# A change to a kernel

A Trainium2 kernel in Tile for eight cores. Each change is traced through the code before it is run; then its result is given, and at the end why.

## The inputs

From the reference program:

~~~python
kernel_name = 'mk_xattn_seq_d1_seqx_r4_c0a098'
~~~

The reference program's inputs, by name, type and shape, before any split over the cores:

~~~text
x: bfloat16 [2, 1024, 256]
ctx_768: bfloat16 [2, 154, 192]
L0_xattn_ln1_g: bfloat16 [256]
L0_xattn_ln1_b: bfloat16 [256]
L0_xattn_ln2_g: bfloat16 [256]
L0_xattn_ln2_b: bfloat16 [256]
L0_xattn_ln3_g: bfloat16 [256]
L0_xattn_ln3_b: bfloat16 [256]
L0_xattn_sa_wq: bfloat16 [256, 1024]
L0_xattn_sa_wk: bfloat16 [256, 1024]
L0_xattn_sa_wv: bfloat16 [256, 1024]
L0_xattn_sa_wo: bfloat16 [1024, 256]
L0_xattn_sa_bo: bfloat16 [256]
L0_xattn_ca_wq: bfloat16 [256, 1024]
L0_xattn_ca_wk: bfloat16 [192, 1024]
L0_xattn_ca_wv: bfloat16 [192, 1024]
L0_xattn_ca_wo: bfloat16 [1024, 256]
L0_xattn_ca_bo: bfloat16 [256]
L0_xattn_ff_w1: bfloat16 [256, 2048]
L0_xattn_ff_b1: bfloat16 [2048]
L0_xattn_ff_w2: bfloat16 [1024, 256]
L0_xattn_ff_b2: bfloat16 [256]
~~~

## The kernel

This version passes the check below.

~~~python
import contextlib
import functools
import concourse.bass as bass
from concourse import masks, mybir
from concourse.kernels.custom_comms.operand import DstId, remote_transfer
from concourse.libnrt import (
    TRN2_NUM_CORES_PER_NODE,
    PhysicalAddress,
    get_dma_mask_from_physical,
    logical_to_physical_core_id,
)
BF = mybir.dt.bfloat16
F32 = mybir.dt.float32
ACT = mybir.ActivationFunctionType
ALU = mybir.AluOpType
NODE = TRN2_NUM_CORES_PER_NODE
CHIP = [list(range(8))]
EPS = 1e-5
NH = 16
VW = 65
KW = 512
CW = KW + 2 * 4 * VW
XK = 2 * 154
XW = XK + 2 * 4 * VW
def input_shard_spec():
    return {
        "x": ("core_a", ("core_b", "hbm"), None),
        "ctx_768": ("core_a", None, None),
        "L0_xattn_ca_wk": (None, ("core_b", "hbm")),
        "L0_xattn_ca_wv": (None, ("core_b", "hbm")),
    }
@functools.cache
def phys_table(node):
    return tuple(logical_to_physical_core_id(lg, node, trn_type="TRN2") for lg in range(NODE))
@functools.cache
def routes(node, lg, targets):
    ps = phys_table(node)
    per = min(16, min(bin(get_dma_mask_from_physical(ps[lg], ps[t])).count("1") for t in targets)) // len(targets)
    taken, out = 0, []
    for t in targets:
        free = get_dma_mask_from_physical(ps[lg], ps[t]) & ~taken
        mine = [e for e in range(16) if free >> e & 1][:per]
        assert len(mine) == per
        m = sum(1 << e for e in mine)
        taken |= m
        out.append((t, m))
    return tuple(out)
def arms_n():
    return NODE if phys_table(0) == phys_table(1) else 4 * NODE
def send_to(node, lg, targets, src, dst_of):
    ps = phys_table(node)
    res = []
    for t, m in routes(node, lg, targets):
        pa = PhysicalAddress.from_phys(ps[t])
        dst, sem = dst_of(t)
        res.append(
            remote_transfer(
                dst_ids=[DstId(rid=pa.rid, pnc=pa.pnc)], dma_engine_mask=m, remote_sem=sem, src=src, dst=dst
            )
        )
    return res
def kernel(tc, ins, outs):
    nc = tc.nc
    I = {k.replace("L0_xattn_", ""): v for k, v in ins.items()}
    out = outs[0]
    SYNC = mybir.DependencyInfo(mybir.DependencyClass.Sync, mybir.DependencyReason.DATA)
    ENG = mybir.EngineType
    with (
        tc.sbuf_pool(name="const", bufs=1) as cp,
        tc.sbuf_pool(name="work", bufs=3) as wp,
        tc.psum_pool(name="psc", bufs=2) as pss,
        tc.psum_pool(name="psa", bufs=2) as psa,
        tc.psum_pool(name="psm", bufs=2) as psm,
        contextlib.ExitStack() as stack,
    ):
        x_sb = cp.tile([128, 2, 256], BF, name="x_sb")
        nc.sync.dma_start(out=x_sb[:], in_=I["x"].rearrange("o (t p) d -> p (o t) d", p=128))
        vec1 = cp.tile([4, 128], BF, name="vec1")
        for i, n in enumerate(("ln1_g", "ln1_b")):
            nc.scalar.dma_start(out=vec1[2 * i : 2 * i + 2, :], in_=I[n].rearrange("(a b) -> a b", b=128))
        wqkv = cp.tile([128, 3, 2, 1024], BF, name="wqkv")
        WQ = ("sa_wk", "sa_wq", "sa_wv")
        for lo, hi in ((0, 256), (256, 1024)):
            for j, n in enumerate(WQ):
                nc.sync.dma_start(out=wqkv[:, j, :, lo:hi], in_=I[n].rearrange("(k p) n -> p k n", p=128)[:, :, lo:hi])
        ctx_sb = cp.tile([77, 2, 192], BF, name="ctx_sb")
        cwk = cp.tile([96, 2, 256], BF, name="cwk")
        cwv = cp.tile([96, 2, 256], BF, name="cwv")
        nc.sync.dma_start(out=ctx_sb[:], in_=I["ctx_768"].rearrange("o (t p) d -> p (o t) d", p=77))
        nc.sync.dma_start(out=cwk[:], in_=I["ca_wk"].rearrange("(k p) n -> p k n", p=96))
        nc.sync.dma_start(out=cwv[:], in_=I["ca_wv"].rearrange("(k p) n -> p k n", p=96))
        vec2 = cp.tile([24, 128], BF, name="vec2")
        bo = cp.tile([128, 3, 256], BF, name="bo")
        wo = cp.tile([128, 8, 256], BF, name="wo")
        cwq = cp.tile([128, 2, 1024], BF, name="cwq")
        cwo = cp.tile([128, 8, 256], BF, name="cwo")
        w1 = cp.tile([128, 2, 2048], BF, name="w1")
        w2 = cp.tile([128, 8, 256], BF, name="w2")
        def late_loads(after):
            dmas = []
            for i, n in enumerate(("ln2_g", "ln2_b", "ln3_g", "ln3_b")):
                dmas.append((vec2[2 * i : 2 * i + 2, :], I[n].rearrange("(a b) -> a b", b=128)))
            dmas.append((vec2[8:24, :], I["ff_b1"].rearrange("(a b) -> a b", b=128)))
            for j, n in enumerate(("sa_bo", "ca_bo", "ff_b2")):
                dmas.append((bo[:, j], I[n][:].unsqueeze(0).to_broadcast([128, 256])))
            dmas += [
                (wo[:], I["sa_wo"].rearrange("(k p) n -> p k n", p=128)),
                (cwq[:], I["ca_wq"].rearrange("(k p) n -> p k n", p=128)),
                (cwo[:], I["ca_wo"].rearrange("(k p) n -> p k n", p=128)),
                (w1[:], I["ff_w1"].rearrange("(k p) n -> p k n", p=128)),
                (w2[:], I["ff_w2"].rearrange("(k p) n -> p k n", p=128)),
            ]
            for o, i in dmas:
                d = nc.sync.dma_start(out=o, in_=i)
                tc.add_manual_dep(d.ins, after.ins.name, SYNC, reason="after the exchange starts")
        warm = cp.tile([128, 512], BF, name="warm")
        nc.vector.memset(warm[:], 0.0)
        ident = cp.tile([128, 128], BF, name="ident")
        masks.make_identity(nc, ident[:])
        neghalf = cp.tile([128, 2], F32, name="neghalf")
        nc.gpsimd.memset(neghalf[:], -0.5)
        nc.scalar.preload_act_table(ACT.Exp)
        def ps1(shape, dt=F32):
            return psm.tile(shape, dt, tag="m", name="m")
        def heat(ap, n):
            for _ in range(n):
                nc.tensor.matmul(ap, lhsT=warm[:, 0:128], rhs=warm[:], start=True, stop=True, skip_group_check=True)
        def pacc():
            return psa.tile([128, 512], F32, tag="acc", name="acc")
        def psc():
            return pss.tile([128, 2, 512], F32, tag="sc", name="sc")
        vec1T = cp.tile([128, 4], F32, name="vec1T")
        vec2T = cp.tile([128, 24], F32, name="vec2T")
        def ln_stats(src, name):
            st = wp.tile([128, 6], F32, tag="st", name="st")
            nc.vector.bn_stats(out=st[:], in_=src)
            mv = wp.tile([128, 2], F32, tag="mv", name="mv")
            nc.vector.bn_aggr(out=mv[:], in_=st[:])
            ve = wp.tile([128, 1], F32, tag="ve", name="ve")
            nc.vector.tensor_scalar(out=ve[:], in0=mv[:, 1:2], scalar1=EPS, scalar2=None, op0=ALU.add)
            rs = wp.tile([128, 1], F32, tag="rs", name="rs")
            nc.gpsimd.tensor_tensor(out=rs[:], in0=ve[:], in1=neghalf[:, 0:1], op=ALU.pow)
            xh = wp.tile([128, 256], BF, tag="xh", name="xh")
            nc.vector.tensor_scalar(
                out=xh[:], in0=src, scalar1=mv[:, 0:1], scalar2=rs[:], op0=ALU.subtract, op1=ALU.mult
            )
            return xh
        def ln_stats2():
            mv = wp.tile([128, 2, 2], F32, tag="mv2", name="mv2")
            for t in range(2):
                st = wp.tile([128, 6], F32, tag="st", name="st")
                nc.vector.bn_stats(out=st[:], in_=x_sb[:, t])
                nc.vector.bn_aggr(out=mv[:, t], in_=st[:])
            ve = wp.tile([128, 2], F32, tag="ve2", name="ve2")
            nc.vector.tensor_scalar(out=ve[:], in0=mv[:, :, 1], scalar1=EPS, scalar2=None, op0=ALU.add)
            rs = wp.tile([128, 2], F32, tag="rs2", name="rs2")
            nc.gpsimd.tensor_tensor(out=rs[:], in0=ve[:], in1=neghalf[:], op=ALU.pow)
            res = []
            for t in range(2):
                xh = wp.tile([128, 256], BF, tag="xh", name="xh")
                nc.vector.tensor_scalar(out=xh[:], in0=x_sb[:, t], scalar1=mv[:, t, 0:1], scalar2=rs[:, t : t + 1],
                                        op0=ALU.subtract, op1=ALU.mult)
                res.append(xh)
            return res
        def ln_T(xh, g, b, hT, col, act=False):
            if act:
                tps = [ps1([128, 128], BF), psa.tile([128, 128], BF, tag="acc", name="acc")]
            else:
                tp = ps1([128, 2, 128], BF)
                tps = [tp[:, k] for k in range(2)]
            for k in range(2):
                nc.tensor.transpose(tps[k][:], xh[:, k * 128 : k * 128 + 128], ident[:])
            for k in range(2):
                o = hT[:, k, col : col + 128]
                if act and k:
                    nc.scalar.activation(out=o, in_=tps[k][:], func=ACT.Identity, scale=g[:, k : k + 1], bias=b[:, k : k + 1])
                else:
                    nc.vector.tensor_scalar(out=o, in0=tps[k][:], scalar1=g[:, k : k + 1], scalar2=b[:, k : k + 1],
                                            op0=ALU.mult, op1=ALU.add)
        qT = [cp.tile([128, 2, 256], BF, name=f"qT{c}") for c in range(4)]
        kv = [cp.tile([128, CW], BF, name=f"kv{c}") for c in range(4)]
        kvr = [[cp.tile([128, CW], BF, name=f"kvr{c}{i}") for i in range(3)] for c in range(4)]
        gath = [cp.tile([128, 7, 256], BF, name=f"gath{t}") for t in range(2)]
        hT = cp.tile([128, 2, 256], BF, name="hT")
        def kv_views(ap):
            kt = ap[:, 0:KW].rearrange("p (r n) -> p r n", r=2)
            va = ap[:, KW:CW].rearrange("p (t h e) -> p t h e", t=2, h=4)
            return kt, va
        for c in range(4):
            nc.gpsimd.memset(kv_views(kv[c])[1][:, :, :, 64:65], 1.0)
        kxo = cp.tile([128, XW], BF, name="kxo")
        kx = [cp.tile([128, XW], BF, name=f"kx{c}") for c in range(4)]
        def kx_views(ap):
            return (ap[:, 0:XK].rearrange("p (r n) -> p r n", r=2),
                    ap[0:77, XK:XW].rearrange("p (t h e) -> p t h e", t=2, h=4))
        def proj_k(c, j=0, dst=None, eng=None):
            kp = ps1([128, 2, 256]) if j == 0 else pacc()[:].rearrange("p (r n) -> p r n", r=2)
            for r in range(2):
                for k in range(2):
                    lo = c * 256 + r * 128
                    nc.tensor.matmul(kp[:, r], lhsT=wqkv[:, j, k, lo : lo + 128], rhs=hT[:, k],
                                     start=(k == 0), stop=(k == 1))
            if j == 0:
                nc.vector.tensor_copy(out=kv_views(kv[c])[0], in_=kp[:])
            elif c == 0:
                nc.scalar.copy(out=qT[c][:], in_=kp[:])
            else:
                nc.vector.tensor_copy(out=qT[c][:], in_=kp[:])
        def proj_v(c):
            va = kv_views(kv[c])[1]
            vp = ps1([128, 2, 256])
            for t in range(2):
                for k in range(2):
                    nc.tensor.matmul(vp[:, t], lhsT=hT[:, k, t * 128 : t * 128 + 128],
                                     rhs=wqkv[:, 2, k, c * 256 : c * 256 + 256], start=(k == 0), stop=(k == 1))
            src = vp[:].rearrange("p t (h e) -> p t h e", h=4)
            if c == 0:
                return nc.vector.tensor_copy(out=va[:, :, :, 0:64], in_=src)
            return nc.scalar.copy(out=va[:, :, :, 0:64], in_=src)
        ctxT = cp.tile([96, 2, 154], BF, name="ctxT")
        def f_vec2():
            vps = ps1([128, 24], BF)
            nc.tensor.transpose(vps[:], vec2[:], ident[0:24, 0:24])
            nc.vector.tensor_copy(out=vec2T[:], in_=vps[:])
        def f_ctxT():
            cps = ps1([96, 2, 2, 78], BF)
            for k in range(2):
                for t in range(2):
                    nc.tensor.transpose(cps[:, k, t, 0:77], ctx_sb[:, t, k * 96 : k * 96 + 96], ident[0:77, 0:77])
            nc.vector.tensor_copy(out=ctxT[:].rearrange("p k (t n) -> p k t n", t=2), in_=cps[:, :, :, 0:77])
        def f_k2():
            kp = ps1([128, 2, 154])
            for r in range(2):
                for k in range(2):
                    nc.tensor.matmul(kp[:, r], lhsT=cwk[:, k, r * 128 : r * 128 + 128],
                                     rhs=ctxT[:, k], start=(k == 0), stop=(k == 1))
            nc.vector.tensor_copy(out=kx_views(kxo)[0], in_=kp[:])
        def f_v2():
            vp = ps1([77, 2, 256])
            for t in range(2):
                for k in range(2):
                    nc.tensor.matmul(vp[:, t], lhsT=ctxT[:, k, t * 77 : t * 77 + 77], rhs=cwv[:, k],
                                     start=(k == 0), stop=(k == 1))
            nc.vector.tensor_copy(out=kx_views(kxo)[1][:, :, :, 0:64], in_=vp[:].rearrange("p t (h e) -> p t h e", h=4))
        class Chunk:
            def __init__(self, qsel, ksel, vsel, part, oT, c):
                self.q, self.k, self.v, self.part, self.oT, self.c = qsel, ksel, vsel, part, oT, c
                self.acc = None
                self.pts = {}
            def qk(self, u, items):
                n = len(items)
                part = self.part
                sc = psc()
                for s, (r, kt) in enumerate(items):
                    for hh in range(2):
                        lo = hh * 64
                        nc.tensor.matmul(sc[0:part, hh, s * 128 : s * 128 + 128],
                                         lhsT=self.k(r, kt)[lo : lo + 64], rhs=self.q(r)[lo : lo + 64],
                                         start=True, stop=True)
                pt = wp.tile([128, 2, 512], BF, tag="pt", name="pt", bufs=12)
                nc.scalar.activation(out=pt[0:part], in_=sc[0:part], func=ACT.Exp, scale=0.125)
                self.pts[u] = (pt, items)
            def pv(self, u, last=False):
                first = self.acc is None
                if first:
                    self.acc = pacc()
                pt, items = self.pts.pop(u)
                for s, (r, kt) in enumerate(items):
                    for hh in range(2):
                        idx = r * 2 + hh
                        nc.tensor.matmul(self.acc[:, idx * VW : idx * VW + VW],
                                         lhsT=pt[0 : self.part, hh, s * 128 : s * 128 + 128], rhs=self.v(r, kt, hh),
                                         start=first, stop=last and s >= len(items) - 2, skip_group_check=True)
                        first = False
            def norm(self):
                a = self.acc[:, 0 : 4 * VW].rearrange("p (h e) -> p h e", e=VW)
                rr = wp.tile([128, 4], F32, tag="r", name="r")
                nc.vector.reciprocal(out=rr[:], in_=a[:, :, 64])
                self.o = wp.tile([128, 256], BF, tag="o", name="o")
                nc.vector.tensor_tensor(
                    out=self.o[:].rearrange("p (h e) -> p h e", e=64), in0=a[:, :, 0:64],
                    in1=rr[:].unsqueeze(2).to_broadcast([128, 4, 64]), op=ALU.mult,
                )
            def trans(self):
                tp = ps1([128, 2, 128], BF)
                for j in range(2):
                    nc.tensor.transpose(tp[:, j], self.o[:, j * 128 : j * 128 + 128], ident[:])
                nc.vector.tensor_copy(out=self.oT[:, 2 * self.c : 2 * self.c + 2], in_=tp[:])
        def self_chunk(t, c, oT):
            def src(kt):
                return kv_views(kv[c][:] if kt < 2 else kvr[c][kt // 2 - 1][:])
            return Chunk(
                lambda r: qT[c][:, r, t * 128 : t * 128 + 128],
                lambda r, kt: src(kt)[0][:, r, (kt % 2) * 128 : (kt % 2) * 128 + 128],
                lambda r, kt, hh: src(kt)[1][:, kt % 2, r * 2 + hh],
                128, oT, c,
            )
        def cross_chunk(c, q2T, oT):
            return Chunk(
                lambda r: q2T[:, 2 * c + r],
                lambda r, kt: kx_views(kx[c])[0][:, r, kt * 77 : kt * 77 + 77],
                lambda r, kt, hh: kx_views(kx[c])[1][:, kt, 2 * r + hh],
                77, oT, c,
            )
        ops = {}
        def out_proj_a(key, oT, w, n=6):
            ops[key] = ps1([128, 256])
            for j in range(n):
                nc.tensor.matmul(ops[key][:], lhsT=oT[:, j], rhs=w[:, j], start=(j == 0), stop=False)
        def out_proj_b(key, oT, w, res, dst, n=6):
            ps = ops.pop(key)
            for j in range(n, 8):
                nc.tensor.matmul(ps[:], lhsT=oT[:, j], rhs=w[:, j], start=False, stop=(j == 7))
            nc.vector.tensor_tensor(out=dst, in0=ps[:], in1=res, op=ALU.add)
        def T(shape, dt, name):
            return [cp.tile(shape, dt, name=f"{name}{t}") for t in range(2)]
        xb, x1, x1b, x2, x2b = (T([128, 256], F32, n) for n in ("xb", "x1", "x1b", "x2", "x2b"))
        oT, oT2, q2T, fT = (T([128, 8, 128], BF, n) for n in ("oT", "oT2", "q2T", "fT"))
        h2T, h3T = (T([128, 2, 128], BF, n) for n in ("h2T", "h3T"))
        y = T([128, 256], BF, "y")
        ge = [[cp.tile([128, 512], F32, name=f"ge{t}{g}") for g in range(2)] for t in range(2)]
        def p_out1a(t):
            nc.gpsimd.tensor_tensor(out=xb[t][:], in0=x_sb[:, t], in1=bo[:, 0], op=ALU.add)
            out_proj_a((1, t), oT[t], wo)
        def p_out1b(t):
            out_proj_b((1, t), oT[t], wo, xb[t][:], x1[t][:])
        xh2, xh3 = {}, {}
        def p_ln2a(t):
            xh2[t] = ln_stats(x1[t][:], "2")
            nc.gpsimd.tensor_tensor(out=x1b[t][:], in0=x1[t][:], in1=bo[:, 1], op=ALU.add)
        def p_ln2b(t):
            ln_T(xh2[t], vec2T[:, 0:2], vec2T[:, 2:4], h2T[t], 0, act=t == 1)
        qps = {}
        def p_q2h(t, g, n):
            qps[t, g] = ps1([128, 4, 128])
            heat(qps[t, g][:].rearrange("p a b -> p (a b)"), n)
        def p_q2(t, g):
            qp = qps[t, g] if (t, g) in qps else ps1([128, 4, 128])
            for j in range(4):
                for k in range(2):
                    nc.tensor.matmul(qp[:, j], lhsT=cwq[:, k, (4 * g + j) * 128 : (4 * g + j) * 128 + 128],
                                     rhs=h2T[t][:, k], start=(k == 0), stop=(k == 1))
            if t:
                nc.scalar.copy(out=q2T[t][:, 4 * g : 4 * g + 4], in_=qp[:])
            else:
                nc.vector.tensor_copy(out=q2T[t][:, 4 * g : 4 * g + 4], in_=qp[:])
        def p_out2a(t):
            out_proj_a((2, t), oT2[t], cwo)
        def p_out2b(t):
            out_proj_b((2, t), oT2[t], cwo, x1b[t][:], x2[t][:])
        def p_ln3a(t):
            xh3[t] = ln_stats(x2[t][:], "3")
            nc.gpsimd.tensor_tensor(out=x2b[t][:], in0=x2[t][:], in1=bo[:, 2], op=ALU.add)
        def p_ln3b(t):
            ln_T(xh3[t], vec2T[:, 4:6], vec2T[:, 6:8], h3T[t], 0, act=t == 1)
        fps = {}
        def p_gate(t, g):
            ps = pacc()
            for j in range(4):
                m = 4 * g + j
                for k in range(2):
                    nc.tensor.matmul(ps[:, j * 128 : j * 128 + 128], lhsT=w1[:, k, 1024 + m * 128 : 1152 + m * 128],
                                     rhs=h3T[t][:, k], start=(k == 0), stop=(k == 1))
            for j in range(4):
                m = 4 * g + j
                nc.scalar.activation(out=ge[t][g][:, j * 128 : j * 128 + 128], in_=ps[:, j * 128 : j * 128 + 128],
                                     func=ACT.Gelu, bias=vec2T[:, 16 + m : 17 + m])
        def p_a(t, g):
            if t not in fps:
                fps[t] = psc()
            for j in range(4):
                m = 4 * g + j
                ps = fps[t][:, g, j * 128 : j * 128 + 128]
                for k in range(2):
                    nc.tensor.matmul(ps, lhsT=w1[:, k, m * 128 : m * 128 + 128], rhs=h3T[t][:, k],
                                     start=(k == 0), stop=(k == 1))
            for j in range(4):
                m = 4 * g + j
                nc.vector.scalar_tensor_tensor(out=fT[t][:, m], in0=fps[t][:, g, j * 128 : j * 128 + 128],
                                               scalar=vec2T[:, 8 + m : 9 + m], in1=ge[t][g][:, j * 128 : j * 128 + 128],
                                               op0=ALU.add, op1=ALU.mult)
        def p_ff2(t):
            ps = ps1([128, 256])
            for m in range(8):
                nc.tensor.matmul(ps[:], lhsT=fT[t][:, m], rhs=w2[:, m], start=(m == 0), stop=(m == 7))
            nc.vector.tensor_tensor(out=y[t][:], in0=ps[:], in1=x2b[t][:], op=ALU.add)
        LOC = [(r, kt) for kt in range(2) for r in range(2)]
        REM = [[(r, kt) for kt in (2 * i, 2 * i + 1) for r in range(2)] for i in (2, 1, 3)]
        S = {(t, c): self_chunk(t, c, oT[t]) for t in range(2) for c in range(4)}
        X = {(t, c): cross_chunk(c, q2T[t], oT2[t]) for t in range(2) for c in range(4)}
        cc = stack.enter_context(
            tc.collective(replica_groups=CHIP, shared_outs=[k[:] for k in sum(kvr, []) + kx + gath], sems=12)
        )
        CH = [(t, c) for t in range(2) for c in range(4)]
        order = tc.manual_schedule(engines={ENG.PE, ENG.Activation})
        with order:
            wps = psc()
            heat(wps[:, 0], 9)
            vps = ps1([128, 4], BF)
            nc.tensor.transpose(vps[:], vec1[:], ident[0:4, 0:4])
            nc.vector.tensor_copy(out=vec1T[:], in_=vps[:])
            xh = ln_stats2()
            nc.gpsimd.memset(kxo[:], 1.0)
            ln_T(xh[0], vec1T[:, 0:2], vec1T[:, 2:4], hT, 0, act=True)
            ln_T(xh[1], vec1T[:, 0:2], vec1T[:, 2:4], hT, 128, act=True)
            gate = None
            pend = []
            for c in range(4):
                for part in range(3):
                    if part == 0:
                        proj_k(c)
                    elif part == 1:
                        proj_k(c, 1)
                    else:
                        g = proj_v(c)
                        if c == 3:
                            gate = g
                        pend += [(0, c), (1, c)]
                    if part != 1 and (c or part == 2) and part != 2 and pend:
                        k = pend.pop(0)
                        S[k].qk(0, LOC)
                    elif part == 2 and c and pend:
                        k = pend.pop(0)
                        S[k].qk(0, LOC)
            f_ctxT()
            for k, f in zip(pend, (f_k2, f_v2)):
                S[k].qk(0, LOC)
                f()
            assert len(pend) == 2
            S[CH[0]].pv(0)
            S[CH[1]].pv(0)
        late_loads(gate)
        for arm in tc.SwitchCoreId([ENG.Pool], n=arms_n()):
            lg, node = arm.logical, arm.node_id_4 & 1
            me = lg % 4
            def own(c):
                if c < 4:
                    to = {lg ^ 1: (kvr[c][0][:], cc.sems[5 + c].sem), lg ^ 2: (kvr[c][1][:], cc.sems[c].sem)}
                else:
                    to = {t: (kx[me][:], cc.sems[9 if t != lg ^ 2 else 4].sem) for t in (lg, lg ^ 1, lg ^ 2)}
                cc.remote_dma_fused(send_to(node, lg, tuple(to), kv[c][:] if c < 4 else kxo[:], to.get))
            def forward(c):
                src = kvr[c][1] if c < 4 else kx[me ^ 2]
                dst = kvr[c][2] if c < 4 else src
                cc.wait_inc(cc.sems[c], 8 if c < 4 else 5, acquire=[src[:]])
                cc.remote_dma_fused(send_to(node, lg, (lg ^ 1,), src[:], lambda t: (dst[:], cc.sems[5 + c].sem)))
            for f, c in ((own, 0), (own, 1), (own, 2), (forward, 0), (own, 3), (forward, 1), (own, 4), (forward, 2),
                         (forward, 3), (forward, 4)):
                f(c)
        for c in range(4):
            cc.wait_inc(cc.sems[5 + c], 24, acquire=[kvr[c][0][:], kvr[c][2][:]])
        cc.wait_inc(cc.sems[9], 26, acquire=[k[:] for k in kx])
        fill1 = [None, lambda: p_out1a(0), lambda: p_out1b(0), lambda: p_ln2a(0), None, lambda: p_ln2b(0),
                 lambda: p_q2(0, 0), lambda: p_q2(0, 1)]
        fills = {(3, 2): [f_vec2], (4, 2): fill1}
        with tc.manual_schedule(engines={ENG.PE, ENG.Activation}):
            units = [(i, u) for i in range(8) for u in (1, 2, 3)]
            queue = []
            trans = []
            def finish_unit(i):
                n, u = units[i]
                ch = S[CH[n]]
                if u == 2 and 0 < n < 7:
                    S[CH[n + 1]].pv(0)
                ch.pv(u, last=(u == 3))
                if u == 3:
                    ch.norm()
                    trans.append((i + 1, ch))
                while trans and trans[0][0] <= i:
                    trans.pop(0)[1].trans()
            for i, (n, u) in enumerate(units):
                S[CH[n]].qk(u, REM[u - 1])
                queue += fills.pop((n, u), [])
                if i >= 2:
                    finish_unit(i - 2)
                if queue:
                    f = queue.pop(0)
                    if f:
                        f()
            assert not queue
            finish_unit(len(units) - 2)
            X[0, 0].qk(0, LOC)
            finish_unit(len(units) - 1)
            X[0, 1].qk(0, LOC)
            def cross_done(t, c):
                X[t, c].pv(0, last=True)
                X[t, c].norm()
            p_out1a(1)
            cross_done(0, 0)
            trans.pop(0)[1].trans()
            assert not trans
            X[0, 2].qk(0, LOC)
            p_out1b(1)
            p_ln2a(1)
            cross_done(0, 1)
            X[0, 0].trans()
            X[0, 3].qk(0, LOC)
            cross_done(0, 2)
            X[0, 1].trans()
            cross_done(0, 3)
            p_q2h(1, 0, 2)
            p_ln2b(1)
            p_q2(1, 0)
            X[0, 2].trans()
            X[1, 0].qk(0, LOC)
            p_q2(1, 1)
            X[0, 3].trans()
            X[1, 1].qk(0, LOC)
            p_out2a(0)
            p_out2b(0)
            p_ln3a(0)
            cross_done(1, 0)
            X[1, 2].qk(0, LOC)
            cross_done(1, 1)
            X[1, 0].trans()
            X[1, 3].qk(0, LOC)
            X[1, 1].trans()
            cross_done(1, 2)
            p_ln3b(0)
            X[1, 2].trans()
            p_out2a(1)
            cross_done(1, 3)
            p_gate(0, 0)
            X[1, 3].trans()
            p_out2b(1)
            p_ln3a(1)
            p_gate(0, 1)
            p_a(0, 0)
            p_a(0, 1)
            p_ln3b(1)
            p_gate(1, 0)
            p_gate(1, 1)
            p_ff2(0)
            p_a(1, 0)
            p_a(1, 1)
            p_ff2(1)
        for arm in tc.SwitchCoreId([ENG.Pool, ENG.SP], n=arms_n()):
            lg, node = arm.logical, arm.node_id_4 & 1
            r, root = lg % 8, lg - lg % 8
            if r:
                for t in range(2):
                    cc.remote_dma_fused(
                        send_to(node, lg, (root,), y[t][:], lambda _: (gath[t][:, r - 1], cc.sems[10 + t].sem))
                    )
            else:
                cc.wait_entry_barrier(synchronizes=[gath[t][:] for t in range(2)])
                for t in range(2):
                    cc.wait_inc(cc.sems[10 + t], 3 * 16 + 4 * 8, acquire=[gath[t][:]])
                for t in range(2):
                    o = out.rearrange("b (c t p) d -> t p (b c) d", t=2, p=128)[t]
                    nc.sync.dma_start(out=o[:, 0], in_=y[t][:])
                    nc.sync.dma_start(out=o[:, 1:8], in_=gath[t][:])
~~~

## The check

Each version is built for the chip and then run in the instruction-level simulator with its race detector on. The run must end, and the outputs must be finite and agree with the reference within bounds. A version can fail by a data race, a semaphore race, a deadlock, NaN or inf, wrong values, a read of memory that it has not written, or a refusal by the build. The simulator fills memory that was never written with NaN and refuses most reads of bytes that still belong to an earlier tile. Tile gives a tile its slot at its first write; tiles of one tag take their slots in the order in which the code first writes them, while other ready work may be reordered; a deadlock over slots is found when the kernel is built.

## Change 1, to the kernel above

~~~diff
--- before.py
+++ after.py
@@ -68,9 +68,9 @@
     with (
         tc.sbuf_pool(name="const", bufs=1) as cp,
         tc.sbuf_pool(name="work", bufs=3) as wp,
-        tc.psum_pool(name="psc", bufs=2) as pss,
-        tc.psum_pool(name="psa", bufs=2) as psa,
-        tc.psum_pool(name="psm", bufs=2) as psm,
+        tc.psum_pool(name="psc", bufs=3) as pss,
+        tc.psum_pool(name="psa", bufs=1) as psa,
+        tc.psum_pool(name="psm", bufs=1) as psm,
         contextlib.ExitStack() as stack,
     ):
         x_sb = cp.tile([128, 2, 256], BF, name="x_sb")
@@ -117,8 +117,6 @@
         nc.vector.memset(warm[:], 0.0)
         ident = cp.tile([128, 128], BF, name="ident")
         masks.make_identity(nc, ident[:])
-        neghalf = cp.tile([128, 2], F32, name="neghalf")
-        nc.gpsimd.memset(neghalf[:], -0.5)
         nc.scalar.preload_act_table(ACT.Exp)
         def ps1(shape, dt=F32):
             return psm.tile(shape, dt, tag="m", name="m")
@@ -136,10 +134,8 @@
             nc.vector.bn_stats(out=st[:], in_=src)
             mv = wp.tile([128, 2], F32, tag="mv", name="mv")
             nc.vector.bn_aggr(out=mv[:], in_=st[:])
-            ve = wp.tile([128, 1], F32, tag="ve", name="ve")
-            nc.vector.tensor_scalar(out=ve[:], in0=mv[:, 1:2], scalar1=EPS, scalar2=None, op0=ALU.add)
             rs = wp.tile([128, 1], F32, tag="rs", name="rs")
-            nc.gpsimd.tensor_tensor(out=rs[:], in0=ve[:], in1=neghalf[:, 0:1], op=ALU.pow)
+            nc.gpsimd.tensor_scalar(out=rs[:], in0=mv[:, 1:2], scalar1=EPS, scalar2=-0.5, op0=ALU.add, op1=ALU.pow)
             xh = wp.tile([128, 256], BF, tag="xh", name="xh")
             nc.vector.tensor_scalar(
                 out=xh[:], in0=src, scalar1=mv[:, 0:1], scalar2=rs[:], op0=ALU.subtract, op1=ALU.mult
@@ -151,10 +147,8 @@
                 st = wp.tile([128, 6], F32, tag="st", name="st")
                 nc.vector.bn_stats(out=st[:], in_=x_sb[:, t])
                 nc.vector.bn_aggr(out=mv[:, t], in_=st[:])
-            ve = wp.tile([128, 2], F32, tag="ve2", name="ve2")
-            nc.vector.tensor_scalar(out=ve[:], in0=mv[:, :, 1], scalar1=EPS, scalar2=None, op0=ALU.add)
             rs = wp.tile([128, 2], F32, tag="rs2", name="rs2")
-            nc.gpsimd.tensor_tensor(out=rs[:], in0=ve[:], in1=neghalf[:], op=ALU.pow)
+            nc.gpsimd.tensor_scalar(out=rs[:], in0=mv[:, :, 1], scalar1=EPS, scalar2=-0.5, op0=ALU.add, op1=ALU.pow)
             res = []
             for t in range(2):
                 xh = wp.tile([128, 256], BF, tag="xh", name="xh")
@@ -162,20 +156,20 @@
                                         op0=ALU.subtract, op1=ALU.mult)
                 res.append(xh)
             return res
-        def ln_T(xh, g, b, hT, col, act=False):
-            if act:
-                tps = [ps1([128, 128], BF), psa.tile([128, 128], BF, tag="acc", name="acc")]
+        def ln_T(xh, g, b, hT, col, pool=None, act=()):
+            if act == (1,):
+                tps = [ps1([128, 128], BF)[:], psa.tile([128, 128], BF, tag="acc", name="acc")[:]]
             else:
-                tp = ps1([128, 2, 128], BF)
+                tp = pool or ps1([128, 2, 128], BF)
                 tps = [tp[:, k] for k in range(2)]
             for k in range(2):
-                nc.tensor.transpose(tps[k][:], xh[:, k * 128 : k * 128 + 128], ident[:])
+                nc.tensor.transpose(tps[k], xh[:, k * 128 : k * 128 + 128], ident[:])
             for k in range(2):
                 o = hT[:, k, col : col + 128]
-                if act and k:
-                    nc.scalar.activation(out=o, in_=tps[k][:], func=ACT.Identity, scale=g[:, k : k + 1], bias=b[:, k : k + 1])
+                if k in act:
+                    nc.scalar.activation(out=o, in_=tps[k], func=ACT.Identity, scale=g[:, k : k + 1], bias=b[:, k : k + 1])
                 else:
-                    nc.vector.tensor_scalar(out=o, in0=tps[k][:], scalar1=g[:, k : k + 1], scalar2=b[:, k : k + 1],
+                    nc.vector.tensor_scalar(out=o, in0=tps[k], scalar1=g[:, k : k + 1], scalar2=b[:, k : k + 1],
                                             op0=ALU.mult, op1=ALU.add)
         qT = [cp.tile([128, 2, 256], BF, name=f"qT{c}") for c in range(4)]
         kv = [cp.tile([128, CW], BF, name=f"kv{c}") for c in range(4)]
@@ -208,12 +202,12 @@
                 nc.vector.tensor_copy(out=qT[c][:], in_=kp[:])
         def proj_v(c):
             va = kv_views(kv[c])[1]
-            vp = ps1([128, 2, 256])
+            vp = psc()[:, 0].rearrange("p (t n) -> p t n", t=2)
             for t in range(2):
                 for k in range(2):
                     nc.tensor.matmul(vp[:, t], lhsT=hT[:, k, t * 128 : t * 128 + 128],
                                      rhs=wqkv[:, 2, k, c * 256 : c * 256 + 256], start=(k == 0), stop=(k == 1))
-            src = vp[:].rearrange("p t (h e) -> p t h e", h=4)
+            src = vp.rearrange("p t (h e) -> p t h e", h=4)
             if c == 0:
                 return nc.vector.tensor_copy(out=va[:, :, :, 0:64], in_=src)
             return nc.scalar.copy(out=va[:, :, :, 0:64], in_=src)
@@ -304,14 +298,14 @@
             )
         ops = {}
         def out_proj_a(key, oT, w, n=6):
-            ops[key] = ps1([128, 256])
+            ops[key] = psc()[:, 0, 0:256] if key[1] else ps1([128, 256])[:]
             for j in range(n):
-                nc.tensor.matmul(ops[key][:], lhsT=oT[:, j], rhs=w[:, j], start=(j == 0), stop=False)
+                nc.tensor.matmul(ops[key], lhsT=oT[:, j], rhs=w[:, j], start=(j == 0), stop=False)
         def out_proj_b(key, oT, w, res, dst, n=6):
             ps = ops.pop(key)
             for j in range(n, 8):
-                nc.tensor.matmul(ps[:], lhsT=oT[:, j], rhs=w[:, j], start=False, stop=(j == 7))
-            nc.vector.tensor_tensor(out=dst, in0=ps[:], in1=res, op=ALU.add)
+                nc.tensor.matmul(ps, lhsT=oT[:, j], rhs=w[:, j], start=False, stop=(j == 7))
+            nc.vector.tensor_tensor(out=dst, in0=ps, in1=res, op=ALU.add)
         def T(shape, dt, name):
             return [cp.tile(shape, dt, name=f"{name}{t}") for t in range(2)]
         xb, x1, x1b, x2, x2b = (T([128, 256], F32, n) for n in ("xb", "x1", "x1b", "x2", "x2b"))
@@ -329,21 +323,23 @@
             xh2[t] = ln_stats(x1[t][:], "2")
             nc.gpsimd.tensor_tensor(out=x1b[t][:], in0=x1[t][:], in1=bo[:, 1], op=ALU.add)
         def p_ln2b(t):
-            ln_T(xh2[t], vec2T[:, 0:2], vec2T[:, 2:4], h2T[t], 0, act=t == 1)
-        qps = {}
-        def p_q2h(t, g, n):
-            qps[t, g] = ps1([128, 4, 128])
-            heat(qps[t, g][:].rearrange("p a b -> p (a b)"), n)
-        def p_q2(t, g):
-            qp = qps[t, g] if (t, g) in qps else ps1([128, 4, 128])
-            for j in range(4):
-                for k in range(2):
-                    nc.tensor.matmul(qp[:, j], lhsT=cwq[:, k, (4 * g + j) * 128 : (4 * g + j) * 128 + 128],
-                                     rhs=h2T[t][:, k], start=(k == 0), stop=(k == 1))
-            if t:
-                nc.scalar.copy(out=q2T[t][:, 4 * g : 4 * g + 4], in_=qp[:])
-            else:
-                nc.vector.tensor_copy(out=q2T[t][:, 4 * g : 4 * g + 4], in_=qp[:])
+            ln_T(xh2[t], vec2T[:, 0:2], vec2T[:, 2:4], h2T[t], 0, act=(1,) if t else ())
+        def p_q2(t, g, heats=0):
+            qp = psc()[:, 0] if t and g == 0 else ps1([128, 512])[:]
+            heat(qp, heats)
+            def mms():
+                for j in range(4):
+                    for k in range(2):
+                        nc.tensor.matmul(qp[:, j * 128 : j * 128 + 128],
+                                         lhsT=cwq[:, k, (4 * g + j) * 128 : (4 * g + j) * 128 + 128],
+                                         rhs=h2T[t][:, k], start=(k == 0), stop=(k == 1))
+                o = q2T[t][:, 4 * g : 4 * g + 4]
+                src = qp.rearrange("p (j n) -> p j n", j=4)
+                if t and g == 0:
+                    nc.scalar.copy(out=o, in_=src)
+                else:
+                    nc.vector.tensor_copy(out=o, in_=src)
+            return mms
         def p_out2a(t):
             out_proj_a((2, t), oT2[t], cwo)
         def p_out2b(t):
@@ -352,33 +348,43 @@
             xh3[t] = ln_stats(x2[t][:], "3")
             nc.gpsimd.tensor_tensor(out=x2b[t][:], in0=x2[t][:], in1=bo[:, 2], op=ALU.add)
         def p_ln3b(t):
-            ln_T(xh3[t], vec2T[:, 4:6], vec2T[:, 6:8], h3T[t], 0, act=t == 1)
+            ln_T(xh3[t], vec2T[:, 4:6], vec2T[:, 6:8], h3T[t], 0, act=(1,) if t else ())
         fps = {}
-        def p_gate(t, g):
-            ps = pacc()
-            for j in range(4):
-                m = 4 * g + j
-                for k in range(2):
-                    nc.tensor.matmul(ps[:, j * 128 : j * 128 + 128], lhsT=w1[:, k, 1024 + m * 128 : 1152 + m * 128],
-                                     rhs=h3T[t][:, k], start=(k == 0), stop=(k == 1))
-            for j in range(4):
-                m = 4 * g + j
-                nc.scalar.activation(out=ge[t][g][:, j * 128 : j * 128 + 128], in_=ps[:, j * 128 : j * 128 + 128],
-                                     func=ACT.Gelu, bias=vec2T[:, 16 + m : 17 + m])
-        def p_a(t, g):
-            if t not in fps:
-                fps[t] = psc()
-            for j in range(4):
-                m = 4 * g + j
-                ps = fps[t][:, g, j * 128 : j * 128 + 128]
-                for k in range(2):
-                    nc.tensor.matmul(ps, lhsT=w1[:, k, m * 128 : m * 128 + 128], rhs=h3T[t][:, k],
-                                     start=(k == 0), stop=(k == 1))
-            for j in range(4):
-                m = 4 * g + j
-                nc.vector.scalar_tensor_tensor(out=fT[t][:, m], in0=fps[t][:, g, j * 128 : j * 128 + 128],
-                                               scalar=vec2T[:, 8 + m : 9 + m], in1=ge[t][g][:, j * 128 : j * 128 + 128],
-                                               op0=ALU.add, op1=ALU.mult)
+        def p_gate(t, g, heats=0):
+            if t:
+                ps = psc()[:, 0]
+            else:
+                if (t, 1) not in fps:
+                    fps[t, 1] = psc()
+                ps = fps[t, 1][:, g]
+            heat(ps, heats)
+            def mms():
+                for j in range(4):
+                    m = 4 * g + j
+                    for k in range(2):
+                        nc.tensor.matmul(ps[:, j * 128 : j * 128 + 128], lhsT=w1[:, k, 1024 + m * 128 : 1152 + m * 128],
+                                         rhs=h3T[t][:, k], start=(k == 0), stop=(k == 1))
+            def gelu():
+                for j in range(4):
+                    m = 4 * g + j
+                    nc.scalar.activation(out=ge[t][g][:, j * 128 : j * 128 + 128], in_=ps[:, j * 128 : j * 128 + 128],
+                                         func=ACT.Gelu, bias=vec2T[:, 16 + m : 17 + m])
+            return mms, gelu
+        def p_a(t):
+            ps = psc()
+            for g in range(2):
+                for j in range(4):
+                    m = 4 * g + j
+                    for k in range(2):
+                        nc.tensor.matmul(ps[:, g, j * 128 : j * 128 + 128], lhsT=w1[:, k, m * 128 : m * 128 + 128],
+                                         rhs=h3T[t][:, k], start=(k == 0), stop=(k == 1))
+            def mul():
+                for m in range(8):
+                    g, j = divmod(m, 4)
+                    nc.vector.scalar_tensor_tensor(out=fT[t][:, m], in0=ps[:, g, j * 128 : j * 128 + 128],
+                                                   scalar=vec2T[:, 8 + m : 9 + m], in1=ge[t][g][:, j * 128 : j * 128 + 128],
+                                                   op0=ALU.add, op1=ALU.mult)
+            return mul
         def p_ff2(t):
             ps = ps1([128, 256])
             for m in range(8):
@@ -401,34 +407,24 @@
             nc.vector.tensor_copy(out=vec1T[:], in_=vps[:])
             xh = ln_stats2()
             nc.gpsimd.memset(kxo[:], 1.0)
-            ln_T(xh[0], vec1T[:, 0:2], vec1T[:, 2:4], hT, 0, act=True)
-            ln_T(xh[1], vec1T[:, 0:2], vec1T[:, 2:4], hT, 128, act=True)
-            gate = None
-            pend = []
+            ln_T(xh[0], vec1T[:, 0:2], vec1T[:, 2:4], hT, 0)
+            ln_T(xh[1], vec1T[:, 0:2], vec1T[:, 2:4], hT, 128, act=(0, 1),
+                 pool=psa.tile([128, 2, 128], BF, tag="acc", name="acc"))
+            def pair(c):
+                for t in range(2):
+                    S[t, c].qk(0, LOC)
             for c in range(4):
-                for part in range(3):
-                    if part == 0:
-                        proj_k(c)
-                    elif part == 1:
-                        proj_k(c, 1)
-                    else:
-                        g = proj_v(c)
-                        if c == 3:
-                            gate = g
-                        pend += [(0, c), (1, c)]
-                    if part != 1 and (c or part == 2) and part != 2 and pend:
-                        k = pend.pop(0)
-                        S[k].qk(0, LOC)
-                    elif part == 2 and c and pend:
-                        k = pend.pop(0)
-                        S[k].qk(0, LOC)
-            f_ctxT()
-            for k, f in zip(pend, (f_k2, f_v2)):
-                S[k].qk(0, LOC)
-                f()
-            assert len(pend) == 2
-            S[CH[0]].pv(0)
-            S[CH[1]].pv(0)
+                if c == 0:
+                    proj_k(0)
+                proj_k(c, 1)
+                gate = proj_v(c)
+                if c < 3:
+                    proj_k(c + 1)
+                else:
+                    f_ctxT()
+                    f_k2()
+                pair(c)
+            f_v2()
         late_loads(gate)
         for arm in tc.SwitchCoreId([ENG.Pool], n=arms_n()):
             lg, node = arm.logical, arm.node_id_4 & 1
@@ -450,90 +446,103 @@
         for c in range(4):
             cc.wait_inc(cc.sems[5 + c], 24, acquire=[kvr[c][0][:], kvr[c][2][:]])
         cc.wait_inc(cc.sems[9], 26, acquire=[k[:] for k in kx])
-        fill1 = [None, lambda: p_out1a(0), lambda: p_out1b(0), lambda: p_ln2a(0), None, lambda: p_ln2b(0),
-                 lambda: p_q2(0, 0), lambda: p_q2(0, 1)]
-        fills = {(3, 2): [f_vec2], (4, 2): fill1}
         with tc.manual_schedule(engines={ENG.PE, ENG.Activation}):
-            units = [(i, u) for i in range(8) for u in (1, 2, 3)]
-            queue = []
-            trans = []
-            def finish_unit(i):
-                n, u = units[i]
-                ch = S[CH[n]]
-                if u == 2 and 0 < n < 7:
-                    S[CH[n + 1]].pv(0)
-                ch.pv(u, last=(u == 3))
-                if u == 3:
-                    ch.norm()
-                    trans.append((i + 1, ch))
-                while trans and trans[0][0] <= i:
-                    trans.pop(0)[1].trans()
-            for i, (n, u) in enumerate(units):
-                S[CH[n]].qk(u, REM[u - 1])
-                queue += fills.pop((n, u), [])
-                if i >= 2:
-                    finish_unit(i - 2)
+            order = [(0, c) for c in range(4)] + [(1, c) for c in range(3)] + [("x", c) for c in range(4)] + [(1, 3)]
+            chunk = {k: X[0, k[1]] if k[0] == "x" else S[k] for k in order}
+            units, pvs = [], []
+            for k in order:
+                us = (0,) if k[0] == "x" else (1, 2, 3)
+                if k[0] != "x":
+                    pvs.append((k, 0, len(units), False))
+                for u in us:
+                    pvs.append((k, u, len(units), u == us[-1]))
+                    units.append((k, u))
+            fills = {
+                (0, 2): [f_vec2],
+                (0, 3): [None, lambda: p_out1a(0), lambda: (p_out1b(0), p_ln2a(0)), None, lambda: p_ln2b(0),
+                         lambda: p_q2(0, 0)(), lambda: p_q2(0, 1)()],
+                ("x", 3): [None, lambda: p_out2a(0), lambda: (p_out2b(0), p_ln3a(0))],
+            }
+            queue, trans = [], []
+            def batch(avail):
+                ready = trans[:]
+                trans.clear()
+                for ch, _ in ready:
+                    ch.trans()
+                while pvs and pvs[0][2] <= avail:
+                    k, u, _, last = pvs.pop(0)
+                    chunk[k].pv(u, last=last)
+                    if last:
+                        chunk[k].norm()
+                        trans.append((chunk[k], k))
+                        break
+                for _, k in ready:
+                    queue.extend(fills.pop(k, []))
                 if queue:
                     f = queue.pop(0)
                     if f:
                         f()
-            assert not queue
-            finish_unit(len(units) - 2)
-            X[0, 0].qk(0, LOC)
-            finish_unit(len(units) - 1)
-            X[0, 1].qk(0, LOC)
-            def cross_done(t, c):
-                X[t, c].pv(0, last=True)
-                X[t, c].norm()
+            for i in range(0, len(units), 2):
+                for k, u in units[i : i + 2]:
+                    chunk[k].qk(u, LOC if k[0] == "x" else REM[u - 1])
+                batch(i)
+                if len([p for p in pvs if p[2] <= i]) > 2:
+                    batch(i)
+            while pvs:
+                batch(len(units))
+            assert not fills, fills
             p_out1a(1)
-            cross_done(0, 0)
-            trans.pop(0)[1].trans()
-            assert not trans
-            X[0, 2].qk(0, LOC)
+            trans.pop(0)[0].trans()
             p_out1b(1)
             p_ln2a(1)
-            cross_done(0, 1)
-            X[0, 0].trans()
-            X[0, 3].qk(0, LOC)
-            cross_done(0, 2)
-            X[0, 1].trans()
-            cross_done(0, 3)
-            p_q2h(1, 0, 2)
+            for f in queue:
+                if f:
+                    f()
+            p_ln3b(0)
+            gs = [p_gate(0, g) for g in range(2)]
+            for mms, _ in gs:
+                mms()
+            for _, gelu in gs:
+                gelu()
+            mul = p_a(0)
+            mul()
+            q20 = p_q2(1, 0, 2)
             p_ln2b(1)
-            p_q2(1, 0)
-            X[0, 2].trans()
+            q20()
+            p_q2(1, 1)()
+            nc.scalar.preload_act_table(ACT.Exp)
+            p_ff2(0)
+            def cross_done(c):
+                X[1, c].pv(0, last=True)
+                X[1, c].norm()
             X[1, 0].qk(0, LOC)
-            p_q2(1, 1)
-            X[0, 3].trans()
             X[1, 1].qk(0, LOC)
-            p_out2a(0)
-            p_out2b(0)
-            p_ln3a(0)
-            cross_done(1, 0)
+            cross_done(0)
             X[1, 2].qk(0, LOC)
-            cross_done(1, 1)
             X[1, 0].trans()
+            cross_done(1)
             X[1, 3].qk(0, LOC)
+            nc.scalar.preload_act_table(ACT.Gelu)
             X[1, 1].trans()
-            cross_done(1, 2)
-            p_ln3b(0)
+            cross_done(2)
             X[1, 2].trans()
             p_out2a(1)
-            cross_done(1, 3)
-            p_gate(0, 0)
+            cross_done(3)
             X[1, 3].trans()
             p_out2b(1)
             p_ln3a(1)
-            p_gate(0, 1)
-            p_a(0, 0)
-            p_a(0, 1)
+            g0 = p_gate(1, 0, 6)
             p_ln3b(1)
-            p_gate(1, 0)
-            p_gate(1, 1)
-            p_ff2(0)
-            p_a(1, 0)
-            p_a(1, 1)
+            g0[0]()
+            g0[1]()
+            g1 = p_gate(1, 1)
+            g1[0]()
+            g1[1]()
+            p_a(1)()
             p_ff2(1)
+        for t in range(2):
+            o = out.rearrange("b (c t p) d -> t p (b c) d", t=2, p=128)[t]
+            nc.scalar.dma_start(out=o[:, 0], in_=y[t][:])
         for arm in tc.SwitchCoreId([ENG.Pool, ENG.SP], n=arms_n()):
             lg, node = arm.logical, arm.node_id_4 & 1
             r, root = lg % 8, lg - lg % 8
@@ -548,5 +557,4 @@
                     cc.wait_inc(cc.sems[10 + t], 3 * 16 + 4 * 8, acquire=[gath[t][:]])
                 for t in range(2):
                     o = out.rearrange("b (c t p) d -> t p (b c) d", t=2, p=128)[t]
-                    nc.sync.dma_start(out=o[:, 0], in_=y[t][:])
                     nc.sync.dma_start(out=o[:, 1:8], in_=gath[t][:])
~~~

### Trace

1. The diff, hunk by hunk.
   - Pools: `psc` 2 to 3 bufs, `psa` 2 to 1, `psm` 2 to 1.
   - `neghalf` and `ve` go. `rs` now comes from one GpSimd `tensor_scalar` with add then pow.
   - `ln_T` takes `pool` and a tuple `act`. `proj_v` moves from tag "m" to tag "sc".
   - `out_proj_a` uses "sc" for t=1 and "m" for t=0.
   - `p_q2`, `p_gate` and `p_a` return closures. `p_q2h` goes.
   - The local phase is re-ordered through `pair(c)`, and the early `pv(0)` calls go.
   - The remote phase is a new loop over `order`, `units`, `pvs`, `fills` and `batch`. X[0,c] joins the unit list.
   - The tail is re-ordered, with two `preload_act_table` calls.
   - The store of `y` into `o[:, 0]` leaves the root's arm and is issued from ScalarE on every core.

2. PSUM space. A "sc" tile is [128, 2, 512] F32, 4 KiB or two banks. The sum is 3*2 + 1 + 1 = 8 banks, and the Trainium skill gives 8 banks of 2 KiB per partition. It fits exactly.

3. Is the GpSimd statistic legal? `in0=mv[:, 1:2]` and `mv[:, :, 1]` are SBUF tiles and both scalars are immediates, so GpSimd touches no PSUM. `mv` is written by `bn_aggr` before it. No remaining line names `neghalf` or `ve`. Closed.

4. Local phase with one slot of "m". `ln_T(xh[0], ...)` takes "m"; `ln_T(xh[1], ..., pool=psa.tile(...))` takes "acc". Each is evacuated before the next tile of its tag must be written: `proj_k(0)` uses "m", `proj_k(c, 1)` uses "acc", `proj_v` uses "sc". Each helper writes and drains its tile without another tile of that tag between. `gate` ends as the result of `proj_v(3)`, so `late_loads(gate)` has its name. No slot cycle here.

5. `pt` has `bufs=12`. Eight local `qk(0, LOC)` leave 8 held. At i=0 two more make 10 and two `pv` free 2; i=2 again reaches 10; i=4 reaches 10 and frees 3. The trip i=8 reaches 10 and frees 4. The peak stays at 10, under 12.

6. The unit list. `order` gives A0..A3 = (0,0..3) starting at units 0, 3, 6, 9; B0..B2 = (1,0..2) starting at 12, 15, 18; x0..x3 at 21, 22, 23, 24; B3 at 25 to 27. That is 28 units, two per trip, i = 0, 2, ..., 26. In `pvs`, u=0 and u=1 carry the chunk's start, u=2 start+1, u=3 start+2.

7. `batch` run by hand.
   - i=0: A0 u0, u1.
   - i=2: A0 u2, u3, norm.
   - i=4: A0 trans; A1 u0, u1, u2.
   - i=6: A1 u3, norm. Left with index <= 6: A2 u0, u1, which is 2, so no second batch.
   - i=8: A1 trans; all of A2.
   - i=10: A2 trans; A3 u0, u1, u2; fill (0, 2) runs `f_vec2`.
   - i=12: A3 u3 (index 11), norm. Left: B0 u0, u1, again 2, no second batch.
   - i=14: A3 trans; all of B0; the seven fills of (0, 3) enter `queue` and the first, None, is popped.

8. Can a `trans` on "m" fall between `p_out1a(0)` and `p_out1b(0)`, which hold the single "m" slot? At i=16 the batch does B0 trans, B1 u0 to u2, then `p_out1a(0)`. At i=18 `ready` is empty, since i=16 ended no chunk; B1 u3 ends, then `p_out1b(0)` and `p_ln2a(0)` run. No "m" tile is first written between them, so this suspected slot deadlock does not form.

9. When is `q2T[0]` written, and when does X[0,c] first read it? The remaining queue is None, `p_ln2b(0)`, `p_q2(0, 0)()`, `p_q2(0, 1)()`, one per batch.
   - i=20: `qk` of units 20 and 21 is traced first. Unit 21 is `("x", 0)`, so `X[0, 0].qk(0, LOC)` issues with `rhs=self.q(r)`, that is `lambda r: q2T[:, 2 * c + r]`. The batch then pops None.
   - i=22: `qk` of x1 and x2; the batch pops `p_ln2b(0)`.
   - i=24: `qk` of x3 and B3 u1; the batch pops `p_q2(0, 0)()`, the first writer of `q2T[0][:, 0:4]`.
   - i=26: the batch pops `p_q2(0, 1)()`, the writer of `q2T[0][:, 4:8]`.
   All four cross score matmuls stand in the code before either write.

10. Could another line write `q2T[0]` earlier, or could a second batch bring the queue forward? The only writer is `o = q2T[t][:, 4 * g : 4 * g + 4]` inside `mms()`. `T(...)` only creates the tile. Second batches need more than two ready entries: i=14 leaves 0, i=16 leaves 1 at most (B1 u3 has index 17, so 0), i=18 leaves B2 u0 and u1, i=20 leaves 0. The first second batch is at i=26, where x3, B3 u0, u1 and u2 make 4. It is too late. Dependencies follow the order of tracing, and `tc.manual_schedule` keeps PE in that order, so the read cannot be moved behind the write. In the earlier code `p_q2(0, 1)` sat in `fill1` and was drained before `X[0, 0].qk`, so that order has been lost.

11. The rest. The loop ends with `trans` holding B3 and the queue holding `p_out2a(0)` and the pair after it; `assert not fills` holds, since keys (0, 2), (0, 3) and ("x", 3) are all popped. In the tail, `p_out1a(1)` holds "sc" across `trans` on "m", which is harmless. `p_q2(1, 0, 2)` and `p_gate(1, 0, 6)` take "sc" before `ln_T` takes "m" and "acc", with three "sc" slots, so no cycle shows. The moved store reads `y[t]`, written by `p_ff2`; on the root it covers `o[:, 0]`, disjoint from `o[:, 1:8]`.

12. Weighing. The read in step 9 precedes every write of `q2T[0]` on every schedule, with no race about it. The bytes hold no value of this tile when the PE reads them, and a tile gets its slot only at its first write. The forecast is a read of memory that was never written, at `X[0, 0].qk`. How the builder treats a tile read before its first write does not show in the lines, so a refusal, a slot deadlock or NaN remains a less likely form of the same fault.

Verdict before the run: it reads memory that it has not written, or goes out of bounds (chance of passing: 4 in 100).

### Result

The version was refused by the build.

~~~text
AssertionError: tensor_scalar on nc.gpsimd: op0=add and op1=pow must each be one of bypass, add, subtract, mult, max, min, is_equal, is_gt, is_ge, is_le, is_lt, the Pool engine's TENSOR_SCALAR op set (neuron-cc: NCC_IXCG966 "Instruction engine check failed (Pool)"; a bit-vector op pair is a Vector-engine-only form there, NCC_IBIR766). not_equal and the bit-vector ops run on nc.vector.tensor_scalar; divide, pow, mod and abs_max on neither engine's tensor_scalar
~~~

## Trying a fix

The build refuses a GpSimd `tensor_scalar` whose `op0` is add and `op1` is pow: the printed op set for that instruction has no pow. Step 3 checked only operands and memory. Change 1 wrote the pair twice, in `ln_stats` and in `ln_stats2`, so both need mending. The message allows pow on neither engine's `tensor_scalar`, while the passing kernel formed it as a GpSimd `tensor_tensor` against `neghalf`. A repair has to supply `ve` from a Vector add and that exponent tile. Steps 9 and 10 also hold, a fault that the refusal hid: `X[0, 0].qk` at i=20 precedes both `p_q2` calls at i=24 and i=26. The fill list must put the first before i=20 and the second before unit 23. Merging fills keeps the new unit order, with `p_out1a(0)` and `p_out1b(0)` in one entry because B0's `trans` at i=16 needs the same "m" slot.

~~~diff
--- before.py
+++ after.py
@@ -118,4 +118,6 @@
         ident = cp.tile([128, 128], BF, name="ident")
         masks.make_identity(nc, ident[:])
+        neghalf = cp.tile([128, 2], F32, name="neghalf")
+        nc.gpsimd.memset(neghalf[:], -0.5)
         nc.scalar.preload_act_table(ACT.Exp)
         def ps1(shape, dt=F32):
@@ -136,5 +138,7 @@
             nc.vector.bn_aggr(out=mv[:], in_=st[:])
             rs = wp.tile([128, 1], F32, tag="rs", name="rs")
-            nc.gpsimd.tensor_scalar(out=rs[:], in0=mv[:, 1:2], scalar1=EPS, scalar2=-0.5, op0=ALU.add, op1=ALU.pow)
+            ve = wp.tile([128, 1], F32, tag="ve", name="ve")
+            nc.vector.tensor_scalar(out=ve[:], in0=mv[:, 1:2], scalar1=EPS, scalar2=None, op0=ALU.add)
+            nc.gpsimd.tensor_tensor(out=rs[:], in0=ve[:], in1=neghalf[:, 0:1], op=ALU.pow)
             xh = wp.tile([128, 256], BF, tag="xh", name="xh")
             nc.vector.tensor_scalar(
@@ -149,5 +153,7 @@
                 nc.vector.bn_aggr(out=mv[:, t], in_=st[:])
             rs = wp.tile([128, 2], F32, tag="rs2", name="rs2")
-            nc.gpsimd.tensor_scalar(out=rs[:], in0=mv[:, :, 1], scalar1=EPS, scalar2=-0.5, op0=ALU.add, op1=ALU.pow)
+            ve = wp.tile([128, 2], F32, tag="ve2", name="ve2")
+            nc.vector.tensor_scalar(out=ve[:], in0=mv[:, :, 1], scalar1=EPS, scalar2=None, op0=ALU.add)
+            nc.gpsimd.tensor_tensor(out=rs[:], in0=ve[:], in1=neghalf[:], op=ALU.pow)
             res = []
             for t in range(2):
@@ -460,5 +466,5 @@
             fills = {
                 (0, 2): [f_vec2],
-                (0, 3): [None, lambda: p_out1a(0), lambda: (p_out1b(0), p_ln2a(0)), None, lambda: p_ln2b(0),
+                (0, 3): [lambda: (p_out1a(0), p_out1b(0), p_ln2a(0)), lambda: p_ln2b(0),
                          lambda: p_q2(0, 0)(), lambda: p_q2(0, 1)()],
                 ("x", 3): [None, lambda: p_out2a(0), lambda: (p_out2b(0), p_ln3a(0))],
~~~

Both pow forms return to the accepted instruction. The four fills now run at i=14, 16, 18 and 20, so `q2T[0][:, 0:4]` is written before x0 is scored at i=20 and `[:, 4:8]` before x2 at i=22. No "m" tile stays held across a batch, and PSUM stays at eight banks. The remaining risk is a further hidden fault in the re-ordered tail, the table preloads or the moved store, which the refused build never reached. Chance of passing: 72 in 100.

The patched version passed the check.

The run confirms that the pow mend and the shorter fill list together satisfy the check; the patched version was not run on a chip. No run tested the list alone, so the `q2T[0]` fault stands by count only. The patch cures the refusal. It gives up the fused statistic, the two empty steps of the (0, 3) list and the separate entry for `p_out1a(0)`. The repair did not need a Vector add, as the text before the patch says: add is in the printed set, so only pow had to leave the GpSimd `tensor_scalar`. Moving the cross units to the end of `order` would not by itself mend the read: the first of them would be unit 24, scored at i=24 before that trip's batch pops `p_q2(0, 0)()`.

## Why change 1 failed

The rule comes from the message: each op of a `tensor_scalar` on `nc.gpsimd` must be in Pool's listed set. Before the change the lines were protected by splitting the work: the Vector instruction carried only the add, and pow stood in a GpSimd `tensor_tensor`, a form that the build accepts.

The second rule was not tested by a run of its own: a tile that the core writes itself must be written, in traced order, before a matmul reads it. The drained `fill1` had ensured this for `q2T[0]`.

On a chip. The build refuses this version, so no program exists and nothing reaches a chip.

The trace in hindsight. Step 3 went wrong. It asked "Is the GpSimd statistic legal?" and closed on SBUF operands, immediate scalars and the earlier write by `bn_aggr`. The opcode was never tested against the instruction form.

The printed diff held the warning: the removed code used `pow` only in a `tensor_tensor`, with a constant tile `neghalf` built just to carry -0.5, while the added code moved it to a `tensor_scalar`. No kept line showed that form, so the step should have stayed open instead of closing.

Steps 9 and 10 recount correctly, and the patched version moves both writes ahead of their readers. Step 12 ranked that fault first, although the builder refuses the instruction earlier in tracing. Its verdict named a read of unwritten memory, while the result was a refusal for the opcode.

To carry over. When a change fuses two ops into one GpSimd `tensor_scalar`, check each op against the set that this instruction form accepts on that engine, and not only the operands' memory. An op that stood in a `tensor_tensor` there is no evidence for the fused form.
